# A change to a kernel

A Trainium2 kernel in raw Bass. Each change is traced through the code before it is run; then its result is given, and at the end why.

## The inputs

From the reference program:

~~~python
kernel_name = 'mk_xattn_ffn_d4_seqx_r8_dcf9d3'
~~~

The reference program's inputs, by name, type and shape:

~~~text
x: float32 [32, 128, 128]
ctx_1024: float32 [32, 77, 128]
mask_BxSxS2_if1: int32 [32, 128, 77]
mask_Bx1xSxS2_ik1: int32 [32, 1, 128, 77]
mask_BxSxS2_fk0: float32 [32, 128, 77]
L0_xattn_Wq: float32 [128, 128]
L0_xattn_bq: float32 [128]
L0_xattn_Wk: float32 [128, 128]
L0_xattn_bk: float32 [128]
L0_xattn_Wv: float32 [128, 128]
L0_xattn_bv: float32 [128]
L0_xattn_Wo: float32 [128, 128]
L0_xattn_bo: float32 [128]
L0_ffn_W_in: float32 [2040, 128]
L0_ffn_b_in: float32 [2040]
L0_ffn_W_out: float32 [128, 2040]
L1_xattn_wq: float32 [128, 128]
L1_xattn_wk: float32 [128, 128]
L1_xattn_wv: float32 [128, 128]
L1_xattn_wo: float32 [128, 128]
L1_xattn_bq: float32 [128]
L1_xattn_bk: float32 [128]
L1_xattn_bv: float32 [128]
L1_xattn_bo: float32 [128]
L1_ffn_Wg: float32 [16, 128]
L1_ffn_bias_corr: float32 [16]
L1_ffn_W1: float32 [16, 64, 128]
L1_ffn_W2: float32 [16, 128, 64]
L1_ffn_Ws1: float32 [128, 128]
L1_ffn_Ws2: float32 [128, 128]
L2_xattn_Wq: float32 [128, 128]
L2_xattn_Wk: float32 [128, 128]
L2_xattn_Wv: float32 [128, 128]
L2_xattn_gru_wih: float32 [384, 128]
L2_xattn_gru_whh: float32 [384, 128]
L2_xattn_gru_bih: float32 [384]
L2_xattn_gru_bhh: float32 [384]
L2_xattn_slot_norm_w: float32 [128]
L2_xattn_input_norm_w: float32 [128]
L2_ffn_gate_w: float32 [8, 128]
L2_ffn_gate_b: float32 [8]
L2_ffn_expert_w: float32 [8, 128, 128]
L2_ffn_expert_b: float32 [8, 128]
L3_ffn_W_r: float32 [128, 128]
L3_ffn_W_k: float32 [128, 128]
L3_ffn_W_v: float32 [128, 128]
L3_ffn_mu_r: float32 [128]
L3_ffn_mu_k: float32 [128]
~~~

## The kernel

This version passes the check below. Parts that the changes do not touch are left out, as marked.

~~~python
from contextlib import ExitStack
import numpy as np
import concourse.bass as bass
from concourse import mybir
F32 = mybir.dt.float32
BF16 = mybir.dt.bfloat16
I32 = mybir.dt.int32
U32 = mybir.dt.uint32
ALU = mybir.AluOpType
ACT = mybir.ActivationFunctionType
AX = mybir.AxisListType
SEQS, TOK, DIM, KEYS = 32, 128, 128, 77
GROUP = 4
BLOCKS = SEQS // GROUP
COLS = GROUP * TOK
# ... lines 16 to 22 left out
EXPERTS, EXP_HID, EXP_GROUPS, TOP_GROUPS, TOP_EXPERTS, ROUTE_SCALE = 16, 64, 4, 2, 4, 2.5
PER_GROUP = EXPERTS // EXP_GROUPS
MOE_CHUNKS = EXPERTS * EXP_HID // 128
# ... lines 26 to 28 left out
QUAD = 4
# ... lines 30 to 41 left out
class Chip:
    def __init__(self, nc, top, dram):
        self.nc, self.dram = nc, dram
        sb = lambda name, shape, dt=F32: top.enter_context(nc.sbuf_tensor(name, shape, dt))
# ... lines 46 to 53 left out
        self.bank = top.enter_context(nc.psum_tensor("bank", [128, 8, 512], F32))
# ... lines 55 to 71 left out
    def normalise(self, n, xn):
        for j in range(GROUP):
            b = n * GROUP + j
            last = self.nc.vector.tensor_scalar(
                xn[:, j, :], self.x[:, bass.ds(b, 1), :].rearrange("p a d -> p (a d)"),
                self.mean_var[:, bass.ds(b, 1), 0], self.rstd[:, bass.ds(b, 1)],
                ALU.subtract, ALU.mult)
# ... lines 79 to 89 left out
    def statistics(self, dve, n, seq, ln):
# ... lines 91 to 101 left out
        nc.vector.tensor_scalar(self.mean_var[:, self.rows(n), :], self.block_stats[:, :, :],
                                1.0, None, ALU.mult).then_inc(ln.var_ready, 1)
# ... lines 104 to 131 left out
WEIGHTS = {
# ... lines 133 to 135 left out
    "moe": {"w_route": "moe_w_route", "bias": "moe_bias", "w_up": "moe_w_up",
            "w_down": "moe_w_down", "spread": "moe_spread", "earlier_group": "earlier4",
# ... lines 138 to 140 left out
    "gated": {"w_gate": "gated_w_gate", "b_gate": "gated_b_gate", "w_expert": "gated_w",
              "b_expert": "gated_b", "spread": "gated_spread", "earlier": "earlier8"},
# ... lines 143 to 150 left out
        sb = lambda name, shape, dt=F32: top.enter_context(nc.sbuf_tensor(name, shape, dt))
# ... lines 152 to 190 left out
    def sb(t, shape, dt=F32):
        return ctx.enter_context(nc.sbuf_tensor(f"{name}_{t}", shape, dt))
# ... lines 193 to 196 left out
def load_stream(chip):
    nc, d = chip.nc, chip.dram
    ctx, sb, sem = phase(chip, "load")
    with ctx:
# ... lines 201 to 241 left out
        def _(pool):
# ... lines 243 to 250 left out
            for i, (first, end) in enumerate(parts):
                s = slice(first * GROUP, end * GROUP)
                pool.wait_ge(merged, end)
                nc.gpsimd.tensor_tensor(out=by_block(shifted[:, s]),
                                        in0=by_block(chip.mean_var[:, s, 1]),
                                        in1=bc(chip.ln_eps[:, :], 1, end - first),
                                        op=ALU.add).then_inc(var_shifted, 1)
                pool.wait_ge(var_shifted, i + 1)
                nc.gpsimd.tensor_tensor(out=by_block(chip.rstd[:, s]), in0=by_block(shifted[:, s]),
                                        in1=bc(chip.minus_half[:, :], 1, end - first),
                                        op=ALU.pow)
def tree_ffn(chip):
    nc, d, bank = chip.nc, chip.dram, chip.bank
    ctx, sb, sem = phase(chip, "tree")
    with ctx:
# ... lines 266 to 269 left out
        xnT = sb("xnT", [128, COLS])
# ... lines 271 to 276 left out
        logits_ready, decided, act_ready, counted, masked_ready, product_done = (
            sem("logits_ready"), sem("decided"), sem("act_ready"), sem("counted"),
            sem("masked_ready"), sem("product_done"))
        outT_ready, out_turned, ln = sem("outT_ready"), sem("out_turned"), NormSignals(sem)
        TURN, OUT, IN, COUNT = 0, 1, 2, 6
# ... lines 282 to 288 left out
        def _(pe):
            def turn(n):
                pe.wait_ge(xn_ready, n + 1)
                for j in range(GROUP):
                    last = nc.tensor.transpose(bank[:, TURN, j * TOK:(j + 1) * TOK], xn[:, j, :],
                                               chip.ident[:, :])
                last.then_inc(turned, 1)
            def logits(n, k):
# ... lines 297 to 300 left out
                nc.tensor.matmul(bank[0:m, IN + k % 4, :],
                                 w_in[:, t * NODES + 128 * c:t * NODES + 128 * c + m], xnT[:, :],
# ... lines 303 to 312 left out
            def product(n, t):
                for c in range(2):
                    k = 2 * t + c
                    pe.wait_ge(masked_ready, PER * n + k + 1)
                    nc.tensor.matmul(bank[:, OUT, :], w_out[0:CHUNK[c], t, c, :],
                                     masked[0:CHUNK[c], k % 4, :],
                                     start=(k == 0), stop=(k == PER - 1)).then_inc(product_done, 1)
# ... lines 320 to 323 left out
            def body(n, more):
                for t in range(TREES):
# ... lines 326 to 328 left out
                    elif more:
                        turn(n + 1)
# ... lines 331 to 337 left out
                for j in range(GROUP):
                    last = nc.tensor.transpose(bank[:, TURN, j * TOK:(j + 1) * TOK],
# ... lines 340 to 342 left out
            turn(0)
# ... lines 344 to 346 left out
        def _(act):
# ... lines 348 to 358 left out
            def take_turned(n):
                act.wait_ge(turned, n + 1)
                nc.scalar.copy(xnT[:, :], bank[:, TURN, :]).then_inc(xnT_ready, 1)
            def body(n, more):
# ... lines 363 to 366 left out
                act.wait_ge(product_done, PER * (n + 1))
                nc.scalar.copy(outT[:, :], bank[:, OUT, :]).then_inc(outT_ready, 1)
# ... lines 369 to 378 left out
        def _(dve):
# ... lines 380 to 386 left out
            def mask(n, k):
# ... lines 388 to 391 left out
                if k >= 4:
                    dve.wait_ge(product_done, PER * n + k - 3)
                nc.vector.scalar_tensor_tensor(
                    out=masked[0:m, k % 4, :], in0=bank[0:m, COUNT + c, :],
                    scalar=target[0:m, c:c + 1], in1=act_of[0:m, k % 4, :],
                    op0=ALU.is_equal, op1=ALU.mult).then_inc(masked_ready, 1)
            def body(n, more):
# ... lines 399 to 408 left out
                chip.add_to_x(dve, n, bank[:, TURN, :].rearrange("p (b d) -> p b d", b=GROUP),
# ... lines 410 to 434 left out
    step(nc.vector.tensor_tensor(out=larger, in0=other, in1=own, op=ALU.is_gt))
    step(nc.vector.tensor_tensor(out=equal_or_larger, in0=other, in1=own, op=ALU.is_ge))
def join_ties(nc, step, larger, equal_or_larger, earlier):
    step(nc.vector.tensor_tensor(out=equal_or_larger, in0=equal_or_larger, in1=bc(earlier, 1, GROUP),
                                 op=ALU.mult))
    step(nc.vector.tensor_tensor(out=larger, in0=larger, in1=equal_or_larger, op=ALU.max))
def count_wins(nc, step, larger, rank):
    step(nc.vector.tensor_reduce(rank, larger, AX.X, ALU.add))
def moe_ffn(chip):
    nc, d, bank = chip.nc, chip.dram, chip.bank
    ctx, sb, sem = phase(chip, "moe")
    with ctx:
        E, G, C = EXPERTS, EXP_GROUPS, MOE_CHUNKS + 1
        w = chip.weights["moe"]
        w_route, bias, w_up, w_down, spread, earlier_group, earlier_expert = w.tiles(
# ... lines 450 to 456 stand in the diff
        group_larger = sb("group_larger", [128, GROUP, G, G])
        group_equal = sb("group_equal", [128, GROUP, G, G])
        group_rank = sb("group_rank", [128, GROUP, G])
        allowed = sb("allowed", [128, GROUP, E])
        larger = sb("larger", [128, GROUP, E, E], BF16)
        equal = sb("equal", [128, GROUP, E, E], BF16)
        rank = sb("rank", [128, GROUP, E])
        chosen = sb("chosen", [128, GROUP, E])
        total = sb("total", [128, GROUP])
        weight = sb("weight", [128, GROUP, E])
        rest = sb("rest", [128, GROUP, E])
        parts = sb("parts", [128, GROUP, 128], BF16)
# ... lines 469 to 475 stand in the diff
        routed, scores_ready, step_done, parts_turned, partsT_ready = (
            sem("routed"), sem("scores_ready"), sem("step_done"), sem("parts_turned"),
            sem("partsT_ready"))
        up_ready, relu_ready, square_ready, spread_ready, hidden_ready, product_done = (
            sem("up_ready"), sem("relu_ready"), sem("square_ready"), sem("spread_ready"),
# ... lines 481 to 487 stand in the diff
        @block.tensor
        def _(pe):
            def turn(n):
                pe.wait_ge(xn_ready, n + 1)
                for j in range(GROUP):
                    last = nc.tensor.transpose(bank[:, TURN, j * TOK:(j + 1) * TOK], xn[:, j, :],
                                               chip.ident[:, :])
                last.then_inc(turned, 1)
# ... lines 496 to 502 stand in the diff
            def turn_parts(n):
                pe.wait_ge(step_done, STEPS * (n + 1))
                for j in range(GROUP):
                    last = nc.tensor.transpose(partsT_bank[:, j * TOK:(j + 1) * TOK], parts[:, j, :],
                                               chip.ident16[:, :])
# ... lines 508 to 546 stand in the diff
                                               outT[:, j * TOK:(j + 1) * TOK], chip.ident[:, :])
                last.then_inc(out_turned, 1)
# ... lines 549 to 613 stand in the diff
                    done[0] += 1
                    dve.wait_ge(step_done, STEPS * n + done[0])
                quads = lambda t: t[:, :, :].rearrange("p b (g e) -> p (b g) e", e=PER_GROUP)
# ... lines 617 to 623 stand in the diff
                        size = PER_GROUP - apart
                        add = nc.vector.tensor_tensor(out=pair_sum[:, :, at:at + size],
                                                      in0=c[:, :, 0:size], in1=c[:, :, apart:],
                                                      op=ALU.add)
                        at += size
                        step(add)
                    step(nc.vector.tensor_reduce(flat(group_score), pair_sum[:, :, :], AX.X, ALU.max))
                def group_ranks():
# ... lines 632 to 636 left out
                def allow():
                    step(nc.vector.scalar_tensor_tensor(
                        out=quads(allowed), in0=bc(flat(group_rank), 2, PER_GROUP),
                        scalar=float(TOP_GROUPS), in1=quads(choice), op0=ALU.is_lt, op1=ALU.mult))
# ... lines 641 to 643 left out
                def join_expert_ties():
                    join_ties(nc, step, larger[:, :, :, :], equal[:, :, :, :],
                              earlier_expert[:, :, :])
                def count_expert_wins():
                    count_wins(nc, step, larger[:, :, :, :], rank[:, :, :])
# ... lines 649 to 655 stand in the diff
                    step(nc.vector.scalar_tensor_tensor(
                        out=weight[:, :, :], in0=chosen[:, :, :], scalar=ROUTE_SCALE,
                        in1=bc(total[:, :], 2, E), op0=ALU.mult, op1=ALU.mult))
                def split():
                    bf16_parts(nc, step, weight[:, :, :], rest[:, :, :],
# ... lines 661 to 720 stand in the diff
            chip.clear_last()
            def body(n, u, more, more2):
                chip.rstd_of(pool, n, ln)
            engine_loop_ahead(pool, body)
def bf16_parts(nc, step, value, rest, parts):
    step(nc.vector.tensor_copy(parts[0], value))
    step(nc.vector.tensor_tensor(out=rest, in0=value, in1=parts[0], op=ALU.subtract))
    step(nc.vector.tensor_copy(parts[1], rest))
    step(nc.vector.tensor_tensor(out=rest, in0=rest, in1=parts[1], op=ALU.subtract))
    step(nc.vector.tensor_copy(parts[2], rest))
def gated_ffn(chip):
    nc, d, bank = chip.nc, chip.dram, chip.bank
    ctx, sb, sem = phase(chip, "gated")
    with ctx:
        E, BUFFERS = GATED, 4
        w = chip.weights["gated"]
        w_gate, b_gate, w_expert, b_expert, spread, earlier = w.tiles(
            "w_gate", "b_gate", "w_expert", "b_expert", "spread", "earlier")
        xn = sb("xn", [128, GROUP, DIM])
        xnT = sb("xnT", [128, 2, COLS])
# ... lines 741 to 752 left out
        partsT = sb("partsT", [3 * E, 2, COLS], BF16)
# ... lines 754 to 758 left out
        routed, shift_ready, power_ready, step_done, parts_turned, partsT_ready = (
            sem("routed"), sem("shift_ready"), sem("power_ready"), sem("step_done"),
            sem("parts_turned"), sem("partsT_ready"))
        spread_ready, gated_ready, product_done = (
            sem("spread_ready"), sem("gated_ready"), sem("product_done"))
        outT_ready, out_turned, ln = sem("outT_ready"), sem("out_turned"), NormSignals(sem)
        TURN, ROUTE, OUT, SPREAD, PARTS = 0, 1, 2, 3, 7
        SPREADS = 4
        partsT_bank = bank[:, PARTS, :].bitcast(BF16)
# ... lines 768 to 770 left out
        def _(pe):
            def turn(n):
                pe.wait_ge(xn_ready, n + 1)
                for j in range(GROUP):
                    last = nc.tensor.transpose(bank[:, TURN, j * TOK:(j + 1) * TOK], xn[:, j, :],
                                               chip.ident[:, :])
                last.then_inc(turned, 1)
            def route(n, u):
                pe.wait_ge(xnT_ready, n + 1)
                for j in range(GROUP):
                    last = nc.tensor.matmul(bank[:, ROUTE, j * E:(j + 1) * E],
                                            xnT[:, u, j * TOK:(j + 1) * TOK], w_gate[:, :],
                                            start=True, stop=True)
                last.then_inc(routed, 1)
            def turn_parts(n):
                pe.wait_ge(step_done, STEPS * (n + 1))
                for j in range(GROUP):
                    last = nc.tensor.transpose(partsT_bank[0:3 * E, j * TOK:(j + 1) * TOK],
                                               parts[:, j, :, :].rearrange("p a e -> p (a e)"),
                                               chip.ident16[:, :])
                last.then_inc(parts_turned, 1)
            def spread_gate(n, u, k, first=False):
                if k == 0:
                    pe.wait_ge(partsT_ready, 2 * (n + 1))
                if not first:
                    pe.wait_ge(gated_ready, E * n + k - SPREADS + 1)
                nc.tensor.matmul(bank[:, SPREAD + k % SPREADS, :], spread[:, k, :], partsT[:, u, :],
                                 start=True, stop=True).then_inc(spread_ready, 1)
            def product(n, k):
                pe.wait_ge(gated_ready, E * n + k + 1)
                nc.tensor.matmul(bank[:, OUT, :], w_expert[:, k, :], gated[:, k % BUFFERS, :],
                                 start=False, stop=(k == E - 1)).then_inc(product_done, 1)
            def body(n, u, more, more2):
                nc.tensor.matmul(bank[:, OUT, :], b_expert[:, :], partsT32[:, u, :],
                                 start=True, stop=False)
                for k in range(E):
                    if k == 1 and more:
                        pe.wait_ge(ln.updated, n)
                        route(n + 1, 1 - u)
# ... lines 810 to 812 left out
                if more:
                    turn_parts(n + 1)
                    for k in range(3):
                        spread_gate(n + 1, 1 - u, k)
                if more2:
                    turn(n + 2)
                pe.wait_ge(outT_ready, n + 1)
                for j in range(GROUP):
                    last = nc.tensor.transpose(bank[:, ROUTE, j * TOK:(j + 1) * TOK],
# ... lines 822 to 824 left out
            turn(0)
            route(0, 0)
            turn(1)
            turn_parts(0)
# ... lines 829 to 832 left out
        def _(act):
            def take_turned(n, u, first=False):
                act.wait_ge(turned, n + 1)
                if not first:
                    act.wait_ge(gated_ready, E * (n - 1))
                nc.scalar.copy(xnT[:, u, :], bank[:, TURN, :]).then_inc(xnT_ready, 1)
# ... lines 839 to 843 left out
            def take_parts(n, u):
                act.wait_ge(parts_turned, n + 1)
                nc.scalar.copy(partsT[:, u, :], partsT_bank[0:3 * E, 0:COLS])\
                    .then_inc(partsT_ready, 1)
                nc.scalar.copy(partsT32[:, u, :], partsT_bank[0:3 * E, 0:COLS])\
                    .then_inc(partsT_ready, 1)
            def body(n, u, more, more2):
                if more:
                    exps(n + 1)
                act.wait_ge(product_done, E * (n + 1))
                nc.scalar.copy(outT[:, :], bank[:, OUT, :]).then_inc(outT_ready, 1)
                if more:
                    take_parts(n + 1, 1 - u)
                if more2:
# ... lines 858 to 864 left out
        def _(dve):
            def gates(n):
                done = [0]
                def step(instruction):
                    instruction.then_inc(step_done, 1)
                    done[0] += 1
                    dve.wait_ge(step_done, STEPS * n + done[0])
                def logits():
                    dve.wait_ge(routed, n + 1)
                    step(nc.vector.tensor_tensor(
                        out=logit[:, :, :],
                        in0=bank[:, ROUTE, 0:GROUP * E].rearrange("p (b e) -> p b e", e=E),
# ... lines 877 to 885 left out
                def mix():
                    dve.wait_ge(power_ready, n + 1)
                    step(nc.vector.scalar_tensor_tensor(
                        out=kept[:, :, :], in0=rank[:, :, :], scalar=float(TOP_GATED),
                        in1=power[:, :, :], op0=ALU.is_lt, op1=ALU.mult))
                    step(nc.vector.tensor_reduce(total[:, :], kept[:, :, :], AX.X, ALU.add))
                    step(nc.vector.reciprocal(total[:, :], total[:, :]))
                    step(nc.vector.tensor_tensor(out=gate[:, :, :], in0=kept[:, :, :],
                                                 in1=bc(total[:, :], 2, E), op=ALU.mult))
# ... lines 895 to 898 left out
            def times_gate(n, u, k, first=False):
                dve.wait_ge(spread_ready, E * n + k + 1)
                if not first:
                    dve.wait_ge(product_done, E * n + k - BUFFERS + 1)
                nc.vector.tensor_tensor(out=gated[:, k % BUFFERS, :], in0=xnT[:, u, :],
                                        in1=bank[:, SPREAD + k % SPREADS, :], op=ALU.mult)\
                    .then_inc(gated_ready, 1)
            def body(n, u, more, more2):
# ... lines 907 to 921 left out
                if more2:
# ... lines 923 to 928 left out
                chip.add_to_x(dve, n, bank[:, ROUTE, :].rearrange("p (b d) -> p b d", b=GROUP), ln)
            dve.wait_ge(w.loaded, w.all)
            chip.normalise(0, xn).then_inc(xn_ready, 1)
            for piece in gates(0):
                piece()
# ... lines 934 to 944 left out
def heads_attention(chip, name, clipped):
    nc, d, bank = chip.nc, chip.dram, chip.bank
    ctx, sb, sem = phase(chip, name)
    with ctx:
# ... lines 949 to 961 left out
        xnT = sb("xnT", [128, COLS])
# ... lines 963 to 982 left out
        scores_ready, scores_taken, largest_ready, below_ready, powers_ready = (
            sem("scores_ready"), sem("scores_taken"), sem("largest_ready"), sem("below_ready"),
# ... lines 985 to 990 left out
        SCORES, TURNED, SUMS, MISC = 0, 4, 6, 7
# ... lines 992 to 1008 left out
        def _(pe):
            def turn(n):
                pe.wait_ge(xn_ready, n + 1)
                for j in range(GROUP):
                    last = nc.tensor.transpose(bank[:, MISC, j * TOK:(j + 1) * TOK], xn[:, j, :],
                                               chip.ident[:, :])
                last.then_inc(turned, 1)
            def project_q(n, half):
# ... lines 1017 to 1021 left out
                nc.tensor.matmul(bank[:, MISC, cols], w_q[:, :], xnT[:, cols],
                                 start=True, stop=True).then_inc(q_made, 1)
            def project_k(n, first=False):
                if not first:
# ... lines 1026 to 1036 left out
            def scores(n, i, first=False):
                j, half = divmod(i, 2)
                x = UNITS * n + i
                if i % 4 == 0:
                    pe.wait_ge(q_ready, 2 * n + i // 4 + 1)
                if half == 0:
                    pe.wait_ge(own_ready, GROUP * n + j + 1)
                if not first:
                    pe.wait_ge(scores_taken, x - 1)
                for g in range(2):
                    h = HALF * half + QUAD * g
                    last = nc.tensor.matmul(bank[:, SCORES + 2 * half + g, 0:QUAD * KEYS],
                                            qT[:, j * TOK:(j + 1) * TOK],
                                            own_kT[:, j % 2, h:h + QUAD, :]
                                            .rearrange("p h k -> p (h k)"),
                                            start=True, stop=True)
                last.then_inc(scores_ready, 1)
            def turn_powers(n, i, g, first=False):
# ... lines 1055 to 1057 left out
                if not first:
# ... lines 1059 to 1096 left out
            def body(n, u, more):
                for i in range(UNITS):
                    if i:
                        turn_powers(n, i, 0)
                    if i < UNITS - 2:
                        scores(n, i + 2)
                    elif more:
                        scores(n + 1, i + 2 - UNITS)
# ... lines 1105 to 1107 left out
                    if more:
# ... lines 1109 to 1111 left out
                        elif i == 3:
                            pe.wait_ge(k_ready, n + 2)
                            turn(n + 1)
                        elif i == 4:
                            project_q(n + 1, 0)
                        elif i == 5:
                            pe.wait_ge(q_ready, 2 * n + 3)
                            project_v(n + 1, 0)
                        elif i == 6:
                            pe.wait_ge(v_ready, CHUNKS * (n + 1) + 1)
                            project_q(n + 1, 1)
                        elif i == 7:
# ... lines 1124 to 1136 left out
            turn(0)
            project_q(0, 0)
            project_q(0, 1)
            scores(0, 0, True)
            pe.wait_ge(q_ready, 2)
            project_v(0, 0)
            scores(0, 1, True)
# ... lines 1144 to 1151 left out
        def _(act):
            def take_turned(n):
                act.wait_ge(turned, n + 1)
                nc.scalar.copy(xnT[:, :], bank[:, MISC, :]).then_inc(xnT_ready, 1)
            def take_q(n, half):
                act.wait_ge(q_made, 2 * n + half + 1)
                act.wait_ge(scores_ready, UNITS * n - 4 + 4 * half)
# ... lines 1159 to 1161 left out
            def exps(n, i, first=False):
                x = UNITS * n + i
                act.wait_ge(below_ready, x + 1)
                if not first:
# ... lines 1166 to 1168 left out
            def take_powers(n, i, g, first=False):
                q = 2 * (UNITS * n + i) + g
                act.wait_ge(powers_turned, q + 1)
                if not first:
# ... lines 1173 to 1175 left out
            def take_sums(n, j):
# ... lines 1177 to 1180 left out
                elif j == 0:
                    act.wait_ge(heads_out_ready, GROUP * n)
                nc.scalar.copy(raw[:, j % 2, :, :], sums).then_inc(sums_taken, 1)
            def body(n, more):
                for i in range(UNITS):
# ... lines 1186 to 1190 left out
                    elif more:
# ... lines 1192 to 1194 left out
                    if more:
                        if i == 3:
                            take_turned(n + 1)
                        elif i == 4:
                            take_q(n + 1, 0)
                        elif i == 6:
# ... lines 1201 to 1219 left out
        def _(dve):
# ... lines 1221 to 1240 left out
            def limits(n, first=False):
                if first:
# ... lines 1243 to 1245 left out
                nc.vector.tensor_scalar(limit[:, :, :], mask[:, :, :], 0.0, -1e30, ALU.is_equal,
                                        ALU.mult).then_inc(forbidden, 1)
# ... lines 1248 to 1251 left out
            def softmax(n, i, first=False):
                j, half = divmod(i, 2)
                x = UNITS * n + i
                scores = bank[:, SCORES + 2 * half:SCORES + 2 * half + 2, 0:QUAD * KEYS].rearrange(
                    "p g (h k) -> p g h k", k=KEYS)
                result = below[:, half, :, :].rearrange("p (g h) k -> p g h k", g=2)
                dve.wait_ge(scores_ready, x + 1)
                if clipped:
                    if not first:
                        dve.wait_ge(powers_ready, x - 1)
                    for g in range(2):
                        last = nc.vector.scalar_tensor_tensor(
                            out=result[:, g], in0=scores[:, g], scalar=-CLIP / scale,
# ... lines 1265 to 1267 left out
                    scores = result
                nc.vector.tensor_reduce(largest[:, half, :].rearrange("p (g h) -> p g h", g=2),
                                        scores, AX.X, ALU.max).then_inc(largest_ready, 1)
                if not clipped and not first:
                    dve.wait_ge(powers_ready, x - 1)
                dve.wait_ge(largest_ready, x + 1)
                nc.vector.tensor_tensor(
                    out=result, in0=scores,
# ... lines 1276 to 1279 left out
            def divide(n, j):
# ... lines 1281 to 1285 left out
                nc.vector.tensor_tensor(
                    out=heads_out[:, j, :].rearrange("p (h c) -> p h c", h=HEADS),
                    in0=raw[:, j % 2, :, 0:HEAD_DIM], in1=bc(inverse[:, j % 2, :], 2, HEAD_DIM),
                    op=ALU.mult).then_inc(heads_out_ready, 1)
            def body(n, u, more):
                for i in range(1, UNITS):
                    if i < UNITS - 2:
                        softmax(n, i + 2)
                    elif more:
# ... lines 1295 to 1324 left out
        def _(pool):
            chip.clear_last()
            def own(n, j):
                if j == 0:
                    pool.wait_ge(k_ready, n + 1)
                nc.gpsimd.tensor_tensor(out=own_kT[:, j % 2, :, :], in0=bc(kT[:, j, :], 1, HEADS),
                                        in1=bc(own_head[:, :], 2, KEYS),
                                        op=ALU.mult).then_inc(own_ready, 1)
            def body(n, more):
                pool.wait_ge(scores_ready, UNITS * n + 4)
                own(n, 3)
                if more:
                    for j in range(3):
                        pool.wait_ge(scores_ready, UNITS * n + 2 * (j + 3))
# ... lines 1339 to 1343 left out
            pool.wait_ge(scores_ready, 2)
            own(0, 2)
            engine_loop(pool, body)
def slot_attention(chip):
    nc, d, bank = chip.nc, chip.dram, chip.bank
    ctx, sb, sem = phase(chip, "slots")
    with ctx:
# ... lines 1351 to 1359 left out
        square = each("square", [128, COLS])
# ... lines 1361 to 1371 left out
        spread = each("spread", [128, COLS])
# ... lines 1373 to 1377 left out
        update = each("update", [128, COLS])
# ... lines 1379 to 1396 left out
        scores_ready, offset_ready, powers_ready, shares_ready = (
# ... lines 1398 to 1408 left out
        R, Z, NEW = 0, 1, 2
# ... lines 1410 to 1428 left out
        def _(pe):
            def turn(r, u):
                pe.wait_ge(xn_ready[u], r + 1)
                for j in range(GROUP):
                    last = nc.tensor.transpose(bank[:, 4 * u + 1, seq(j)], xn[u][:, j, :],
                                               chip.ident[:, :])
                last.then_inc(turned[u], 1)
# ... lines 1436 to 1460 left out
            def hidden(r, it, u, first=False):
# ... lines 1462 to 1472 left out
            def scores(r, it, u):
                pe.wait_ge(q_ready[u], count(r, it))
                if it == 0:
                    pe.wait_ge(v_ready[u], r + 1)
                for j in range(GROUP):
                    last = nc.tensor.matmul(bank[0:KEYS, 4 * u + 2, seq(j)],
                                            kT[u][:, j * KEYS:(j + 1) * KEYS],
                                            qT[u][:, seq(j)], start=True, stop=True)
                last.then_inc(scores_ready[u], 1)
# ... lines 1482 to 1568 left out
        def _(act):
# ... lines 1570 to 1591 left out
            def take_rms(r, it, u):
                act.wait_ge(rms_spread[u], count(r, it))
                nc.scalar.copy(spread[u][:, :], bank[:, 4 * u, :]).then_inc(rms_taken[u], 1)
# ... lines 1595 to 1671 left out
        def _(dve):
            OWN = 7
            done = [0]
            def step(r, instruction):
                instruction.then_inc(dve_step, 1)
                done[0] += 1
                dve.wait_ge(dve_step, 2 * SLOT_ITERS * OWN * r + done[0])
# ... lines 1679 to 1681 left out
            def scale_context(r, u):
                dve.wait_ge(context_rms_ready[u], r + 1)
                nc.vector.tensor_tensor(out=unit[u][:, :, :], in0=context[u][:, :, :],
                                        in1=bc(context_rms[u][:, :], 2, DIM),
                                        op=ALU.mult).then_inc(unit_ready[u], 1)
# ... lines 1687 to 1696 left out
            def queries(r, it, u):
                dve.wait_ge(rms_taken[u], count(r, it))
                dve.wait_ge(q_made[u], count(r, it))
                nc.vector.tensor_tensor(out=qT[u][:, :], in0=bank[:, 4 * u + 1, :],
                                        in1=spread[u][:, :], op=ALU.mult).then_inc(q_ready[u], 1)
            def offsets(r, base, it, u):
                dve.wait_ge(scores_ready[u], count(r, it))
# ... lines 1704 to 1706 left out
                nc.vector.tensor_scalar(offset[u][:, :], offset[u][:, :], -scale, None,
                                        ALU.mult).then_inc(offset_ready[u], 1)
            def shares(r, base, it, u):
# ... lines 1710 to 1712 left out
                nc.vector.tensor_tensor(out=by_seq, in0=by_seq, in1=bc(total[u][:, :], 2, TOK),
                                        op=ALU.mult).then_inc(shares_ready[u], 1)
            def mix(r, base, it, u):
# ... lines 1716 to 1722 left out
                nc.vector.tensor_tensor(
                    out=mixed[u][:, :, :].rearrange("p (c j) d -> p c j d", c=2),
                    in0=raw[:, :, :, 0:DIM], in1=bc(by_bank, 3, DIM),
                    op=ALU.mult).then_inc(mixed_ready[u], 1)
# ... lines 1727 to 1736 left out
            def next_h(r, base, it, u):
# ... lines 1738 to 1744 left out
                nc.vector.scalar_tensor_tensor(
                    out=h[u][:, :], in0=h[u][:, :], scalar=0.5, in1=new[u][:, :],
                    op0=ALU.mult, op1=ALU.add).then_inc(h_ready[u], 1)
# ... lines 1748 to 1847 left out
def context_attention(chip):
    nc, d, bank = chip.nc, chip.dram, chip.bank
    ctx, sb, sem = phase(chip, "x3")
    with ctx:
# ... lines 1852 to 1856 left out
        xnT = sb("xnT", [128, 2, COLS])
# ... lines 1858 to 1870 left out
        scores_ready, step_done, below_ready, powers_ready = (
            sem("scores_ready"), sem("step_done"), sem("below_ready"), sem("powers_ready"))
        weight_turned, weightT_ready, summed, ln = (
            sem("weight_turned"), sem("weightT_ready"), sem("summed"), NormSignals(sem))
        TURN, SCORES, WEIGHTS, OUT = 0, 1, 3, 4
# ... lines 1876 to 1893 left out
        def _(pe):
            def turn(n):
                pe.wait_ge(xn_ready, n + 1)
                for j in range(GROUP):
                    last = nc.tensor.transpose(bank[:, TURN, j * TOK:(j + 1) * TOK], xn[:, j, :],
                                               chip.ident[:, :])
                last.then_inc(turned, 1)
            def scores(n, u):
                landed(pe, n, u)
                pe.wait_ge(xnT_ready, n + 1)
                for j in range(GROUP):
                    last = nc.tensor.matmul(bank[:, SCORES + u, j * KEYS:(j + 1) * KEYS],
                                            xnT[:, u, j * TOK:(j + 1) * TOK], ctxT[:, u, j, :],
                                            start=True, stop=True)
                last.then_inc(scores_ready, 1)
# ... lines 1909 to 1930 left out
        def _(act):
            def take_turned(n, u):
                act.wait_ge(turned, n + 1)
                nc.scalar.copy(xnT[:, u, :], bank[:, TURN, :]).then_inc(xnT_ready, 1)
# ... lines 1935 to 1951 left out
        def _(dve):
            done = [0]
            def step(n, instruction):
                instruction.then_inc(step_done, 1)
                done[0] += 1
                dve.wait_ge(step_done, STEPS * n + done[0])
            def logits(n, u):
                done[0] = 0
                landed(dve, n, u)
                dve.wait_ge(scores_ready, n + 1)
# ... lines 1962 to 2008 left out
def mix_ffn(chip):
    nc, d, bank = chip.nc, chip.dram, chip.bank
    ctx, sb, sem = phase(chip, "mix")
    with ctx:
# ... lines 2013 to 2020 left out
        relu = sb("relu", [128, COLS])
        square = sb("square", [128, COLS])
# ... lines 2023 to 2027 left out
        pre_ready, gate_ready, relu_ready, square_ready, value_ready, outT_ready, out_turned, updated = (
            sem("pre_ready"), sem("gate_ready"), sem("relu_ready"), sem("square_ready"),
            sem("value_ready"), sem("outT_ready"), sem("out_turned"), sem("updated"))
        stored = sem("stored")
        TURN, R, K, V, BACK = 0, 1, 2, 3, 4
# ... lines 2033 to 2043 left out
        def _(pe):
            def turn(n):
                pe.wait_ge(xn_ready, n + 1)
                for j in range(GROUP):
                    last = nc.tensor.transpose(bank[:, TURN, j * TOK:(j + 1) * TOK], xn[:, j, :],
                                               chip.ident[:, :])
                last.then_inc(turned, 1)
# ... lines 2051 to 2058 left out
            def body(n, u, more, more2):
                pe.wait_ge(square_ready, n + 1)
# ... lines 2061 to 2077 left out
        def _(act):
# ... lines 2079 to 2082 left out
            def body(n, u, more, more2):
                act.wait_ge(pre_ready, 2 * n + 1)
                nc.scalar.activation(relu[:, :], bank[:, K, :], ACT.Relu).then_inc(relu_ready, 1)
                act.wait_ge(relu_ready, n + 1)
                act.wait_ge(value_ready, n)
                nc.scalar.activation(square[:, :], relu[:, :], ACT.Square)\
                    .then_inc(square_ready, 1)
# ... lines 2090 to 2100 left out
        def _(dve):
            def mix(n, u):
# ... lines 2103 to 2108 left out
                for i in range(2):
                    at = 1 - i
                    dve.wait_ge(scaled_ready, 2 * n + i + 1)
                    nc.vector.scalar_tensor_tensor(
                        out=mixed[:, i, :, :], in0=padded[:, u, :, 0:TOK],
                        scalar=one_less_mu[:, at:at + 1], in1=scaled[:, i, :, :],
                        op0=ALU.mult, op1=ALU.add).then_inc(mixed_ready, 1)
            def body(n, u, more, more2):
# ... lines 2117 to 2124 left out
                nc.vector.scalar_tensor_tensor(
                    out=outT[:, :], in0=gate[:, :], scalar=1.0, in1=bank[:, V, :],
                    op0=ALU.add, op1=ALU.mult).then_inc(outT_ready, 1)
                dve.wait_ge(out_turned, n + 1)
                r = chip.rows(n)
                nc.vector.scalar_tensor_tensor(
                    out=chip.x[:, r, :], in0=bank[:, BACK, :].rearrange(
                        "p (b d) -> p b d", b=GROUP), scalar=0.5, in1=chip.x[:, r, :],
                    op0=ALU.mult, op1=ALU.add).then_inc(updated, 1)
# ... lines 2134 to 2148 left out
    ctx, sb, sem = phase(chip, "store")
# ... lines 2150 to 2168 left out
def ancestor_matrix():
    a = np.zeros((128, NODES), np.float32)
    rights = np.zeros(NODES, np.float32)
    for node in range(1, NODES):
        m = node
        while m:
            up = (m - 1) // 2
# ... lines 2176 to 2180 left out
def layouts(inputs):
# ... lines 2182 to 2213 left out
    up = g["L1_ffn_W1"].reshape(MOE_CHUNKS, 128, DIM)
    up = np.concatenate([up, g["L1_ffn_Ws1"][None]])
# ... lines 2216 to 2252 left out
~~~

## The check

Each version is built for the chip and then run in the instruction-level simulator with its race detector on. The run must end, and the outputs must be finite and agree with the reference within bounds. A version can fail by a data race, a semaphore race, a deadlock, NaN or inf, wrong values, a read of memory that it has not written, or a refusal by the build. The simulator fills memory that was never written with NaN and refuses most reads of bytes that still belong to an earlier tile.

## Change 1, to the kernel above

~~~diff
--- before.py
+++ after.py
@@ -450,7 +450,7 @@
             "w_route", "bias", "w_up", "w_down", "spread", "earlier_group", "earlier_expert")
         xn = sb("xn", [128, GROUP, DIM])
         xnT = sb("xnT", [128, 2, COLS])
-        score = sb("score", [128, GROUP, E])
+        score = sb("score", [128, 2, GROUP, E])
         choice = sb("choice", [128, GROUP, E])
         pair_sum = sb("pair_sum", [128, GROUP * G, 6])
         group_score = sb("group_score", [128, GROUP, G])
@@ -469,7 +469,7 @@
         partsT = sb("partsT", [3 * E, 2, COLS], BF16)
         relu = sb("relu", [128, 2, COLS])
         square = sb("square", [128, 3, COLS])
-        hidden = sb("hidden", [128, 3, COLS])
+        hidden = sb("hidden", [128, 4, COLS])
         outT = sb("outT", [128, COLS])
         xn_ready, turned, xnT_ready = (
             sem("xn_ready"), sem("turned"), sem("xnT_ready"))
@@ -481,7 +481,7 @@
             sem("hidden_ready"), sem("product_done"))
         cleared = sem("cleared")
         outT_ready, out_turned, ln = sem("outT_ready"), sem("out_turned"), NormSignals(sem)
-        TURN, ROUTE, OUT, UP, SPREAD, PARTS = 0, 1, 2, 3, 5, 7
+        TURN, OUT, UP, SPREAD, PARTS, LEAD = 0, 1, 2, 4, 7, 3
         STEPS, BY_GROUPS = 26, 11
         partsT_bank = bank[:, PARTS, :].bitcast(BF16)
         block = ctx.enter_context(nc.Block())
@@ -496,7 +496,7 @@
             def route(n, u):
                 pe.wait_ge(xnT_ready, n + 1)
                 for j in range(GROUP):
-                    last = nc.tensor.matmul(bank[:, ROUTE, j * E:(j + 1) * E],
+                    last = nc.tensor.matmul(bank[:, TURN, j * E:(j + 1) * E],
                                             xnT[:, u, j * TOK:(j + 1) * TOK], w_route[:, :],
                                             start=True, stop=True)
                 last.then_inc(routed, 1)
@@ -508,39 +508,44 @@
                 last.then_inc(parts_turned, 1)
             def up(n, u, k, first=False):
                 if not first:
-                    pe.wait_ge(relu_ready, C * n + k - (1 if k >= 2 else 0))
-                nc.tensor.matmul(bank[:, UP + k % 2, :], w_up[:, k, :], xnT[:, u, :],
+                    pe.wait_ge(relu_ready, C * n + k - 1)
+                nc.tensor.matmul(bank[:, UP + (k + u) % 2, :], w_up[:, k, :], xnT[:, u, :],
                                  start=True, stop=True).then_inc(up_ready, 1)
-                if k < MOE_CHUNKS:
-                    if not first:
-                        pe.wait_ge(hidden_ready, MOE_CHUNKS * n + k - 1)
-                    if k == 0:
-                        pe.wait_ge(partsT_ready, n + 1)
-                    nc.tensor.matmul(bank[:, SPREAD + k % 2, :], spread[:, k, :], partsT[:, u, :],
-                                     start=True, stop=True).then_inc(spread_ready, 1)
+            def spread_weights(n, u, k):
+                if k >= MOE_CHUNKS:
+                    return
+                if k >= 3:
+                    pe.wait_ge(hidden_ready, MOE_CHUNKS * n + k - 2)
+                if k == 0:
+                    pe.wait_ge(partsT_ready, n + 1)
+                nc.tensor.matmul(bank[:, SPREAD + k % 3, :], spread[:, k, :], partsT[:, u, :],
+                                 start=True, stop=True).then_inc(spread_ready, 1)
             def product(n, k):
                 if k < MOE_CHUNKS:
                     pe.wait_ge(hidden_ready, MOE_CHUNKS * n + k + 1)
-                    units = hidden
+                    units, slot = hidden, k % 4
                 else:
                     pe.wait_ge(square_ready, C * n + k + 1)
-                    units = square
-                nc.tensor.matmul(bank[:, OUT, :], w_down[:, k, :], units[:, k % 3, :],
+                    units, slot = square, k % 3
+                nc.tensor.matmul(bank[:, OUT, :], w_down[:, k, :], units[:, slot, :],
                                  start=(k == 0), stop=(k == C - 1)).then_inc(product_done, 1)
             def body(n, u, more, more2):
                 for k in range(C):
-                    if k + 2 < C:
-                        up(n, u, k + 2)
-                    if k == C - 2 and more2:
-                        turn(n + 2)
-                    if k == C - 1 and more2:
-                        route(n + 2, u)
-                    if k == C - 1 and more:
-                        turn_parts(n + 1)
-                        up(n + 1, 1 - u, 0)
+                    if k + LEAD < C:
+                        up(n, u, k + LEAD)
+                        spread_weights(n, u, k + LEAD)
+                    elif more:
+                        if more2 and k == C - 3:
+                            turn(n + 2)
+                        elif more2 and k == C - 2:
+                            route(n + 2, u)
+                        elif k == C - 1:
+                            turn_parts(n + 1)
+                        up(n + 1, 1 - u, k + LEAD - C)
                     product(n, k)
                 if more:
-                    up(n + 1, 1 - u, 1)
+                    for k in range(LEAD):
+                        spread_weights(n + 1, 1 - u, k)
                 pe.wait_ge(outT_ready, n + 1)
                 for j in range(GROUP):
                     last = nc.tensor.transpose(bank[:, TURN, j * TOK:(j + 1) * TOK],
@@ -549,65 +554,72 @@
             pe.wait_ge(w.loaded, w.all)
             turn(0)
             route(0, 0)
-            turn(1)
-            turn_parts(0)
-            route(1, 1)
             up(0, 0, 0, True)
             up(0, 0, 1, True)
+            pe.wait_ge(scores_ready, 1)
+            turn(1)
+            route(1, 1)
+            up(0, 0, 2)
+            turn_parts(0)
+            for k in range(LEAD):
+                spread_weights(0, 0, k)
             engine_loop_ahead(pe, body)
         @block.scalar
         def _(act):
             def take_turned(n, u):
                 act.wait_ge(turned, n + 1)
                 nc.scalar.copy(xnT[:, u, :], bank[:, TURN, :]).then_inc(xnT_ready, 1)
-            def scores(n):
+            def scores(n, u):
                 act.wait_ge(routed, n + 1)
-                nc.scalar.activation(score[:, :, :].rearrange("p b e -> p (b e)"),
-                                     bank[:, ROUTE, 0:GROUP * E], ACT.Sigmoid)\
+                nc.scalar.activation(score[:, u, :, :].rearrange("p b e -> p (b e)"),
+                                     bank[:, TURN, 0:GROUP * E], ACT.Sigmoid)\
                     .then_inc(scores_ready, 1)
             def take_parts(n, u):
                 act.wait_ge(parts_turned, n + 1)
                 nc.scalar.copy(partsT[:, u, :], partsT_bank[0:3 * E, 0:COLS])\
                     .then_inc(partsT_ready, 1)
-            def rectify(n, k, first=False):
+            def rectify(n, u, k, first=False):
                 act.wait_ge(up_ready, C * n + k + 1)
-                act.wait_ge(square_ready, C * n + k)
-                nc.scalar.activation(relu[:, k % 2, :], bank[:, UP + k % 2, :], ACT.Relu)\
+                if not first or k:
+                    act.wait_ge(square_ready, C * n + k)
+                nc.scalar.activation(relu[:, k % 2, :], bank[:, UP + (k + u) % 2, :], ACT.Relu)\
                     .then_inc(relu_ready, 1)
                 act.wait_ge(relu_ready, C * n + k + 1)
-                if k == 2:
+                if k == 2 and not first:
                     act.wait_ge(product_done, C * n)
                 elif not first:
-                    act.wait_ge(hidden_ready, MOE_CHUNKS * n + max(k - 2, 0))
+                    act.wait_ge(hidden_ready, MOE_CHUNKS * n + (k - 2 if k > 2 else k - 1))
                 nc.scalar.activation(square[:, k % 3, :], relu[:, k % 2, :], ACT.Square)\
                     .then_inc(square_ready, 1)
             def body(n, u, more, more2):
-                for k in range(C):
-                    if k + 2 < C:
-                        rectify(n, k + 2)
+                for k in range(LEAD, C):
+                    rectify(n, u, k)
                 if more2:
                     take_turned(n + 2, u)
                 if more:
+                    rectify(n + 1, 1 - u, 0)
+                if more2:
+                    scores(n + 2, u)
+                if more:
+                    rectify(n + 1, 1 - u, 1)
                     take_parts(n + 1, 1 - u)
-                    rectify(n + 1, 0)
-                if more2:
-                    scores(n + 2)
                 act.wait_ge(product_done, C * (n + 1))
                 nc.scalar.copy(outT[:, :], bank[:, OUT, :]).then_inc(outT_ready, 1)
                 if more:
-                    rectify(n + 1, 1)
+                    rectify(n + 1, 1 - u, 2)
             chip.load_table(ACT.Sigmoid)
             take_turned(0, 0)
-            scores(0)
+            scores(0, 0)
+            rectify(0, 0, 0, True)
+            rectify(0, 0, 1, True)
             take_turned(1, 1)
+            scores(1, 1)
             take_parts(0, 0)
-            scores(1)
-            rectify(0, 0, True)
-            rectify(0, 1, True)
+            rectify(0, 0, 2, True)
             engine_loop_ahead(act, body)
         @block.vector
         def _(dve):
-            def routing(n, done_before=0):
+            def routing(n, u, done_before=0):
                 done = [done_before]
                 def step(instruction):
                     instruction.then_inc(step_done, 1)
@@ -617,7 +629,7 @@
                 flat = lambda t: t[:, :, :].rearrange("p b g -> p (b g)")
                 def group_sums():
                     dve.wait_ge(scores_ready, n + 1)
-                    step(nc.vector.tensor_tensor(out=choice[:, :, :], in0=score[:, :, :],
+                    step(nc.vector.tensor_tensor(out=choice[:, :, :], in0=score[:, u, :, :],
                                                  in1=bc(bias[:, :], 1, GROUP), op=ALU.add))
                     c, at = quads(choice), 0
                     for apart in range(1, PER_GROUP):
@@ -649,7 +661,7 @@
                 def weigh():
                     step(nc.vector.scalar_tensor_tensor(
                         out=chosen[:, :, :], in0=rank[:, :, :], scalar=float(TOP_EXPERTS),
-                        in1=score[:, :, :], op0=ALU.is_lt, op1=ALU.mult))
+                        in1=score[:, u, :, :], op0=ALU.is_lt, op1=ALU.mult))
                     step(nc.vector.tensor_reduce(total[:, :], chosen[:, :, :], AX.X, ALU.add))
                     step(nc.vector.tensor_scalar(total[:, :], total[:, :], 1e-20, None, ALU.add))
                     step(nc.vector.reciprocal(total[:, :], total[:, :]))
@@ -661,60 +673,58 @@
                                [parts[:, :, i * E:(i + 1) * E] for i in range(3)])
                 return (group_sums, group_ranks, allow, compare_experts, join_expert_ties,
                         count_expert_wins, weigh, split)
-            def by_groups(n):
-                group_sums, group_ranks, allow, *_ = routing(n)
+            def by_groups(n, u):
+                group_sums, group_ranks, allow, *_ = routing(n, u)
                 group_sums()
                 group_ranks()
                 allow()
             def weigh_hidden(n, k, first=False):
                 dve.wait_ge(square_ready, C * n + k + 1)
                 dve.wait_ge(spread_ready, MOE_CHUNKS * n + k + 1)
-                if k != 2 and not first:
-                    dve.wait_ge(product_done, C * n + k - 2)
-                nc.vector.tensor_tensor(out=hidden[:, k % 3, :], in0=square[:, k % 3, :],
+                if not first and k != 3:
+                    dve.wait_ge(product_done, C * n + (k - 3 if k > 3 else k - 4))
+                nc.vector.tensor_tensor(out=hidden[:, k % 4, :], in0=square[:, k % 3, :],
                                         in1=bank[:, SPREAD + k % 2, :], op=ALU.mult)\
                     .then_inc(hidden_ready, 1)
             def body(n, u, more, more2):
                 if more:
                     *_, compare_experts, join_expert_ties, count_expert_wins, weigh, split = (
-                        routing(n + 1, BY_GROUPS))
-                weigh_hidden(n, 2)
+                        routing(n + 1, 1 - u, BY_GROUPS))
+                weigh_hidden(n, 3)
                 if more2:
                     dve.wait_ge(turned, n + 2)
                     chip.normalise(n + 2, xn).then_inc(xn_ready, 1)
-                weigh_hidden(n, 3)
+                weigh_hidden(n, 4)
                 if more:
                     compare_experts()
-                weigh_hidden(n, 4)
+                weigh_hidden(n, 5)
                 if more:
                     join_expert_ties()
-                weigh_hidden(n, 5)
+                weigh_hidden(n, 6)
                 if more:
                     count_expert_wins()
                     weigh()
-                weigh_hidden(n, 6)
+                weigh_hidden(n, 7)
                 if more:
                     split()
-                weigh_hidden(n, 7)
-                if more:
-                    weigh_hidden(n + 1, 0)
                 if more2:
-                    by_groups(n + 2)
-                if more:
-                    weigh_hidden(n + 1, 1)
+                    by_groups(n + 2, u)
+                if more:
+                    for k in range(LEAD):
+                        weigh_hidden(n + 1, k)
                 dve.wait_ge(out_turned, n + 1)
                 chip.add_to_x(dve, n, bank[:, TURN, :].rearrange("p (b d) -> p b d", b=GROUP), ln)
             dve.wait_ge(w.loaded, w.all)
             nc.vector.memset(parts[:, :, :], 0.0).then_inc(cleared, 1)
             dve.wait_ge(cleared, 1)
             chip.normalise(0, xn).then_inc(xn_ready, 1)
-            for piece in routing(0):
-                piece()
             dve.wait_ge(turned, 1)
             chip.normalise(1, xn).then_inc(xn_ready, 1)
-            weigh_hidden(0, 0, True)
-            weigh_hidden(0, 1, True)
-            by_groups(1)
+            for piece in routing(0, 0):
+                piece()
+            by_groups(1, 1)
+            for k in range(LEAD):
+                weigh_hidden(0, k, True)
             engine_loop_ahead(dve, body)
         @block.gpsimd
         def _(pool):
~~~

### Trace

1. Hunks in order.
 - `score` becomes `[128, 2, GROUP, E]` and `hidden` grows from 3 to 4 slots.
 - Banks become TURN 0, OUT 1, UP 2-3, SPREAD from 4, PARTS 7, with LEAD = 3; ROUTE is gone.
 - `route` writes bank TURN.
 - `up` uses bank `UP + (k + u) % 2` and waits `relu_ready`; `spread_weights` splits off with `SPREAD + k % 3`.
 - `product` takes hidden slot `k % 4` or square slot `k % 3`. The PE body and prologue are reordered.
 - ACT: `scores(n, u)` reads TURN, `rectify` takes `u` and new waits, the body is reordered.
 - DVE: `routing` and `by_groups` take `u`; `weigh_hidden` changes its `product_done` wait and hidden slot; body and prologue move to a lead of three.

2. Constants. MOE_CHUNKS = 16*64/128 = 8, so C = 9. Banks: TURN 0, OUT 1, UP 2 and 3, SPREAD 4, 5 and 6, PARTS 7. No overlap among the regions. SBUF growth is 256 bytes for `score` and 2048 bytes for `hidden` per partition. The rest of the allocation is left out, so no total can be formed.

3. Is bank TURN safe with routing logits in it? `route(0, 0)` waits `xnT_ready` 1, after ACT copied bank 0. The prologue then has `pe.wait_ge(scores_ready, 1)` before `turn(1)`, so the sigmoid read is over. In the body `turn(n + 2)` waits `xn_ready`, raised by DVE after `by_groups(n + 1, ...)`, which waited `scores_ready` n+2. The closing transposes wait `outT_ready` n+1, which ACT raises after `scores(n + 2, u)`. Bank 0 holds.

4. Are the UP banks safe across blocks? For u=0, chunk 8 uses bank 2; the next block, u=1, uses bank 3 for chunk 0, last used by chunk 7. `up(n + 1, 1 - u, 0)` waits `relu_ready` 9(n+1)-1, meaning chunk 7 was rectified. Chunk 1 waits 9(n+1), covering chunk 8. In the prologue chunk 2 waits 1, covering chunk 0. Parity and counts agree.

5. `square` slots: chunk 0 of the next block waits `hidden_ready` 8n+7, so chunk 6, last in slot 0, was read. Chunk 1 waits 8n+8, covering chunk 7. Chunk 2 waits `product_done` 9(n+1), covering the product of chunk 8 in slot 2. Chunk 3 waits 8n+1 in its own block. Each slot is released by its reader.

6. `hidden` slots: chunk k above 3 waits `product_done` 9n+k-3, the product of chunk k-4. Chunk 0 waits 9n-4, the product of the earlier chunk 4. Chunk 3 skips the wait, but `rectify(n, u, 3)` follows `rectify(n, u, 2)` on ACT, which waited `product_done` 9n; `square_ready` 9n+4 carries that to DVE. In block 0 the slot is fresh. This closes.

7. Deadlock in the prologue? PE needs `xn_ready` 2 for `turn(1)`; DVE gives it after `turned` 1, before any routing. ACT runs `rectify(0, 0, 0, True)` and chunk 1 on matmuls PE already issued, then takes `turned` 2 and `routed` 2. DVE needs `scores_ready` 1 and 2, then PE's `turn_parts(0)` needs `step_done` 26. `take_parts` raises `partsT_ready` 1 and the three spreads run. No cycle.

8. Deadlock in a middle trip? At k=6 PE issues `turn(n + 2)`, fed by DVE after `weigh_hidden(n, 3)`. At k=7 `route` needs `take_turned`, which follows `rectify` of chunk 8, whose `up` went out at k=5. At k=8 `turn_parts(n + 1)` needs `split`, after `weigh_hidden(n, 7)`, which needs only `product_done` 9n+5-1 = 9n+4. On the last trip `more` is false and the leading pieces drop out on all engines. It advances.

9. Do the spread writer and reader agree on the bank? PE writes `bank[:, SPREAD + k % 3, :]`. The context line in `weigh_hidden` still reads `in1=bank[:, SPREAD + k % 2, :]`. Chunks 0 to 7:
 - written: 4, 5, 6, 4, 5, 6, 4, 5
 - read: 4, 5, 4, 5, 4, 5, 4, 5
 Chunks 2, 3, 4 and 5 disagree. Chunk 2 reads bank 4, holding chunk 0's spread or chunk 3's, while its own sits in bank 6.

10. Is the read of bank 4 for chunk 2 ordered with PE's write of chunk 3 there? In body n=0, k=0, PE issues `up(0, 0, 3)` after `relu_ready` 2, then `spread_weights(0, 0, 3)` after `hidden_ready` 0+3-2 = 1. That value comes from `weigh_hidden(0, 0, True)`. DVE's `weigh_hidden(0, 2, True)` waits `square_ready` 3 and `spread_ready` 3, met by chunk 2. Neither `hidden_ready` 1 nor `relu_ready` 2 implies that chunk 2's read has ended, and `spread_ready` 3 does not imply that chunk 3's write has ended. Nothing orders the two. They touch the same bank on all partitions; the Trainium skill's PSUM page says a TensorE write and a VectorE read of one bank and quadrant collide rather than being arbitrated.

11. Other pairs. Chunk 3 reads bank 5, and the write of chunk 4 there waits `hidden_ready` 2, only chunk 1's read: unordered again. Chunk 4 reads bank 4 and chunk 6's write waits for 4, chunk 3's read. The wait `k - 2` fits a three-bank reader, which this one is not.

12. Memory state: bank 4 has been written before the chunk 2 read, so no unwritten bytes are met there, and the values are finite.

13. Weighing. Even under a lucky order, chunk 2 multiplies by another chunk's routing weights, so final values would be wrong. That is seen only when outputs are compared. The unordered access pair of step 10 arises earlier, at the first block's entry, and exists by the semaphore graph on every schedule, so the race detector should stop first. The forecast is a data race on PSUM bank 4, with wrong values as the runner-up.

Verdict before the run: it fails with a data race (chance of passing: 2 in 100).

### Result

The version failed with a data race.

~~~text
PsumBankConflict: PSUM bank conflict (core 0): PE WRITE(bank) and the earlier DVE READ(bank) both use PSUM bank 4, partitions 0-31, and nothing orders them: the earlier instruction is DVE instruction #1418 and engine PE is only synchronized with DVE instructions through #1416.
Prior Instruction I-6508 : DVE TensorTensor wait:S[moe_spread_ready]>=3 out=[dt.float32@moe_hidden_set+1024:[[2048, 128], [1, 512]]] in=[dt.float32@moe_square_set+1024:[[1536, 128], [1, 512]], dt.float32@bank_set+2048:[[4096, 128], [1, 512]]] op=AluOpType.mult  update:S[moe_hidden_ready]++1
Current Instruction I-5742 :  PE Matmult wait:S[moe_hidden_ready]>=R[PE_tmp_5739] out=[dt.float32@bank_set+2048:[[4096, 128], [1, 512]]] in=[dt.bfloat16@moe_partsT_set:[[1024, 48], [1, 512]], dt.bfloat16@moe_spread_set+384:[[1024, 48], [1, 128]]] start_tensor_calc=True stop_tensor_calc=True tile_size=(64, 128) tile_position=(0, 0)  update:S[moe_spread_ready]++1
~~~

## Trying a fix

Steps 9 and 10 found it: DVE #1418, waiting `moe_spread_ready` 3, is chunk 2 reading bank 4; the PE matmul with `spread` offset 384 is chunk 3, synchronised only through #1416, chunk 0. The read must use `k % 3`, matching the writer and its `k - 2` wait.

~~~diff
--- before.py
+++ after.py
@@ -685,5 +685,5 @@
                     dve.wait_ge(product_done, C * n + (k - 3 if k > 3 else k - 4))
                 nc.vector.tensor_tensor(out=hidden[:, k % 4, :], in0=square[:, k % 3, :],
-                                        in1=bank[:, SPREAD + k % 2, :], op=ALU.mult)\
+                                        in1=bank[:, SPREAD + k % 3, :], op=ALU.mult)\
                     .then_inc(hidden_ready, 1)
             def body(n, u, more, more2):
~~~

Chunk k now reads the bank its own spread filled, and `hidden_ready` 8n+k-2 covers chunk k-3, that bank's last reader. Chunks 0 to 2 of the next block follow `product(n, 7)`, whose wait for 8n+8 covers every earlier read. No count or space changes. The square, hidden, UP and TURN handoffs recount cleanly, so the remaining risk is a second fault in the reordered bodies or in a left-out line. Chance of passing: 93 in 100.

The patched version passed the check.

The run confirms that `k % 3` in `weigh_hidden` ends the bank conflict and yields values within bounds; the patched version was not run on a chip. It cures the fault: each chunk multiplies by its own spread, and no wait is added. It gives up no part of the change, since the lead of three and the third SPREAD bank stay.

## Why change 1 failed

The rule comes from the code: a guard that waits for the read of chunk k-3 makes the write of chunk k safe only if neither chunk between them reads the bank that chunk k writes, unless another wait covers that read.

Before the change, writer and reader both used `k % 2`, and the wait for `MOE_CHUNKS * n + k - 1` covered chunk k-2's read.

A chip would give wrong results too: chunks 2 to 5 are read from the wrong banks, and an overlap in one bank and quadrant raises `PSUM_COLLISION` (not run).

The trace in hindsight. Steps 9 and 10 decided it: step 9 found the mismatched moduli, and step 10 named the exact pair.

Step 11's further unordered pairs follow from the code but were not reported by a run; the same repair removes them. Step 13's wrong values were not reached, because the conflict stopped the first run; the patched version lacks that fault too.

In step 8, "needs only" is true of the `product_done` wait alone: `weigh_hidden(n, 7)` also waits for `square_ready` 9n+8 and `spread_ready` 8n+8. Both can be met before `split`, so the conclusion stands.

Step 2 left the space total open; the build settles that it fits. The patched version's pass also supports steps 3 to 7 on bank 0, the UP banks, the slots and the prologue, in the simulator.

To carry over. When a change alters how many slots or PSUM banks a buffer rotates through, compare the index expression at every writer and reader, including unchanged context lines, and recompute which read each guard waits for.
